# A change to a kernel

A Trainium2 kernel in raw Bass. Each change is traced through the code before it is run; then its result is given, and at the end why.

## The inputs

From the reference program:

~~~python
kernel_name = 'mk_adaln_d2_jaxref_r8_97fc39'
~~~

The reference program's inputs, by name, type and shape:

~~~text
L0_attn_x: float32 [4, 1024, 128]
L0_attn_norm1_g: float32 [128]
L0_attn_norm1_b: float32 [128]
L0_attn_qkv_w: float32 [384, 128]
L0_attn_proj_w: float32 [128, 128]
L0_attn_proj_b: float32 [128]
L0_attn_norm2_g: float32 [128]
L0_attn_norm2_b: float32 [128]
L0_attn_fc1_w: float32 [512, 128]
L0_attn_fc1_b: float32 [512]
L0_attn_fc2_w: float32 [128, 512]
L0_attn_fc2_b: float32 [128]
L0_ffn_shared_up: float32 [2, 64, 128]
L0_ffn_shared_down: float32 [2, 128, 64]
L0_ffn_routed_up: float32 [16, 64, 128]
L0_ffn_routed_down: float32 [16, 128, 64]
L0_ffn_router_w: float32 [16, 128]
L0_c: float32 [4, 128]
L0_wmod: float32 [128, 768]
L1_attn_ln_gamma: float32 [128]
L1_attn_ln_beta: float32 [128]
L1_attn_Wq: float32 [128, 1024]
L1_attn_Wk: float32 [128, 1024]
L1_attn_Wv: float32 [128, 1024]
L1_attn_Wo: float32 [1024, 128]
L1_ffn_gate_W: float32 [8, 128]
L1_ffn_w1_e: float32 [8, 128, 512]
L1_ffn_w3_e: float32 [8, 128, 512]
L1_ffn_w2_e: float32 [8, 512, 128]
L1_ffn_w1_s: float32 [8, 128, 64]
L1_ffn_w3_s: float32 [8, 128, 64]
L1_ffn_w2_s: float32 [8, 64, 128]
L1_c: float32 [4, 128]
L1_wmod: float32 [128, 768]
~~~

## The kernel

This version passes the check below. Parts that the changes do not touch are left out, as marked.

~~~python
from contextlib import ExitStack
import numpy as np
import concourse.bass as bass
from concourse import mybir
F32 = mybir.dt.float32
F32R = mybir.dt.float32r
BF16 = mybir.dt.bfloat16
I32 = mybir.dt.int32
ACT = mybir.ActivationFunctionType
ALU = mybir.AluOpType
AX = mybir.AxisListType
B, N, D = 4, 1024, 128
T = N // 128
HALF = 512
NHALF = N // HALF
TPH = T // NHALF
# ... lines 17 to 19 left out
HID = 512
FC = HID // 128
# ... lines 22 to 24 left out
PAIRS = H1 // 2
# ... lines 26 to 32 left out
MODS = 6
# ... lines 34 to 68 left out
def constants():
# ... lines 70 to 75 left out
    for k in range(CH0 - 1):
        for part in range(3):
            c[part * GW + 2 * k, C_SELB + 128 * k:C_SELB + 128 * k + 64] = 1
            c[part * GW + 2 * k + 1, C_SELB + 128 * k + 64:C_SELB + 128 * k + 128] = 1
# ... lines 80 to 89 left out
    for t in range(T):
        cols = slice(C_AUXQ + 128 * t, C_AUXQ + 128 * t + 128)
# ... lines 92 to 106 left out
LN_ORDER, NORM_ORDER, TURN_ORDER, COPY_ORDER = [], [], [], []
for b_ in range(B):
    behind_ = b_ > 0
    LN_ORDER += [f"c0{b_ - 1}"] * behind_ + [f"a2{b_}"] + [f"c1{b_ - 1}"] * behind_ + [f"b0{b_}"]
    NORM_ORDER += [f"a2{b_}"] + [f"c0{b_ - 1}", f"c1{b_ - 1}"] * behind_ + [f"b0{b_}"]
    TURN_ORDER += [f"a1{b_}", f"a2{b_}"] + [f"c1{b_ - 1}"] * behind_ + [f"b0{b_}"]
    COPY_ORDER += [f"a1{b_}", f"a2{b_}", f"b0{b_}"]
LN_ORDER += [f"c0{B - 1}", f"c1{B - 1}"]
NORM_ORDER += [f"c0{B - 1}", f"c1{B - 1}"]
TURN_ORDER += [f"c1{B - 1}"]
for order_ in (LN_ORDER, NORM_ORDER, TURN_ORDER, COPY_ORDER):
    order_ += [f"d{b_}" for b_ in range(B)]
LN_TAGS = {tag: i for i, tag in enumerate(LN_ORDER)}
NORM_TAGS = {tag: i for i, tag in enumerate(NORM_ORDER)}
TR_TAGS = {tag: i for i, tag in enumerate(TURN_ORDER)}
# ... lines 122 to 128 stand in the diff
BATCH_SEMS = (
    ["ln_moments", "ln_eps", "ln_rstd", "ln_norm", "modulated", "turned", "hT_dve", "hT_act",
     "mod_in", "vec_copied", "next_mod", "h_free",
      "f_moments", "f_eps", "f_rstd", "f_h", "f_xn", "wfc2_scaled", "wdown_scaled"]
    + ["q0_mm", "k0_mm", "q0_min", "k0_min", "q0_exp", "k0_exp", "q0_done", "k0_done", "v0_copied",
       "kv_mm", "kv_masked", "ks_masked", "num_mm", "v0_ones", "den_eps", "den_inv", "o0_tok", "o0_turned", "o0_done", "o0_done_a",
       "proj_mm", "h_bias", "x1_done", "x1_bias", "fc1_mm", "fc1_act", "fc2_mm", "x1_scaled", "x_ready", "xa_done"]
    + [f"{t}_{n}" for t in ("rb",) for n in ("mm", "sub", "exp", "steps", "lo", "turned", "rows")]
# ... lines 137 to 144 left out
def network(nc, a):
# ... lines 146 to 152 left out
    with ctx:
        def sb(name, shape, dt=F32):
            return ctx.enter_context(nc.sbuf_tensor(name, shape, dt))
        S = {n: ctx.enter_context(nc.semaphore(n)) for n in BATCH_SEMS}
# ... lines 157 to 162 left out
        E = {**{f"t_out{i}": S[n] for i, n in enumerate(("wh_in0", "wh_in1", "wv_in", "hT_in")[:YBUF])}, **{f"m_y_in{b}": S[n] for b, n in enumerate(("aux_in0", "aux_in1", "tab_in0", "tab_in1"))}, "w_hi": S["vec_copied"], "w_lo": S["h_free"], "t_lo": S["xd_done"], "w_copy": S["next_mod"], "t_turned": S["turned"], "t_T": S["hT_act"], "t_w1": S["w1_mm"], "t_w3": S["w3_mm"], "t_silu": S["silu_done"],
             "c_kept": S["ydT_copied"], "t_gate": S["gates"], "t_idx": S["dests"], "t_gu": S["gu_done"], "t_gu_turned": S["yd_turned"], "t_guT": S["hT_dve"],
             "t_down": S["downd_mm"], "t_y": S["ydT_copied"], "m_x_in": S["mod_in"],
             "m_sum": S["x1_done"], "m_scaled": S["x1_scaled"], "m_done": S["x_ready"], "m_out": S["next_mod"]}
        wqkv0 = sb("wqkv0", [128, 3 * D])
# ... lines 168 to 176 left out
        vecs = sb("vecs", [128, 4 + FC + 2])
        biasb = sb("biasb", [128, 2, D])
# ... lines 179 to 193 left out
        xs = sb("xs", [128, B, N])
        xn = sb("xn", [128, T, D])
        hT = sb("hT", [128, N])
        big = sb("big", [128, 4 + RING, N])
        A = big[:, 0:8, :]
# ... lines 199 to 252 left out
        P = ctx.enter_context(nc.psum_tensor("P", [128, 8, HALF], F32))
        def tok_(t):
            return t.rearrange("p (t d) -> p t d", d=D)
        v0x = A[:, 4:6, :].rearrange("p a b -> p (a b)")[:, 0:T * (D + 1)].rearrange("p (t c) -> p t c", c=D + 1)
# ... lines 257 to 274 left out
        MG = (FC + CH0) * D
        modg = pflat[:, MG:MG + 2 * B * D].rearrange("p (b m d) -> p b m d", m=2, d=D)
# ... lines 277 to 295 left out
        def banks(i, n=2, rows=slice(0, 128)):
            return P[rows, i:i + n, :].rearrange("p a b -> p (a b)")
        def tiles(i):
            return P[:, i:i + 2, :].rearrange("p a (t d) -> p (a t) d", d=D)
        def half(t, i):
            return t[:, i * HALF:(i + 1) * HALF]
        def tok(t):
            return t.rearrange("p (t d) -> p t d", d=D)
        def over(v, shape):
            return v.unsqueeze(1).to_broadcast(shape)
# ... lines 306 to 308 left out
        def bank_t(i, t):
            return P[:, i + t // TPH, (t % TPH) * D:(t % TPH + 1) * D]
# ... lines 311 to 322 left out
        def _(sp):
            sp.dma_start(cT[:, :, :], a["cT"]).then_inc(G["modw_in"], 16)
            sp.dma_start(tok(xs[:, 0, :]), a["x"][0]).then_inc(G["x_in"], 16)
# ... lines 326 to 359 left out
            sp.sem_inc(S["mod_in"], 1)
            sp.wait_ge(G["x_in"], 16)
            for b in range(1, B):
                sp.dma_start(tok(xs[:, b, :]), a["x"][b]).then_inc(G["x_in"], 16)
# ... lines 364 to 391 left out
            sp.dma_start(tail, over(empty[:, 0:rest // 4], [128, 4, rest // 4])).then_inc(G["filled"], 16)
# ... lines 393 to 403 left out
            for i, part in enumerate((whigh, wraw)):
                sp.dma_start(wparts[i].rearrange("g p c -> p g c"), part.bitcast(F32).rearrange("p (g c) -> p g c", c=2 * DH1)).then_inc(G["wparts_out"], 16)
            for b in range(B):
                part = blank[:, b * quarter * chunk:(b + 1) * quarter * chunk].rearrange("p (a c) -> p a c", c=chunk)
                sp.dma_start(part, over(empty, [128, quarter, chunk])).then_inc(G["filled"], 16)
                if b == B - 1:
                    sp.wait_ge(S["up_mm"], EACH["up_mm"] * B)
                    sp.dma_start(hT[:, :], hkeep[0]).then_inc(S["hT_in"], 16)
# ... lines 412 to 424 left out
            def next_pair(p, g, new_batch=None, qk=True):
# ... lines 426 to 439 left out
                if new_batch is not None:
                    sp.dma_start(hT[:, :], hkeep[(new_batch + 1) % B]).then_inc(S["hT_in"], 16)
# ... lines 442 to 503 left out
            for b in range(B):
                for c in range(K1N):
                    rows = yrows[c * NTOK + b * N:c * NTOK + (b + 1) * N, :].rearrange("(t p) d -> p t d", p=128)
                    sp.dma_start(tok(big[:, 2 * b + c, :]), rows).then_inc(E[f"m_y_in{b}"], 16)
            for b in range(B):
                sp.wait_ge(E["m_done"], b + 1)
                sp.dma_start(a["out"][b], tok(xs[:, b, :])).then_inc(E["m_out"], 16)
# ... lines 511 to 514 left out
        def _(pool):
# ... lines 516 to 536 left out
            def scale(b, out, w, m, sem):
                pool.tensor_tensor(out, w, over(modg[:, b, m, :], list(w.shape)), ALU.mult).then_inc(S[sem], 1)
            def inverse_root(tag, halves=range(NHALF)):
                s = tag[0] == "c"
                for i in halves:
                    ts = slice(i * TPH, (i + 1) * TPH)
                    pool.wait_ge(S["ln_eps"], NHALF * LN_TAGS[tag] + i + 1)
                    pool.tensor_tensor(rstds[s][:, ts], vepss[s][:, ts], halfneg[:, ts], ALU.pow).then_inc(S["ln_rstd"], 1)
            def scaled_out(s, n):
                pool.wait_ge(S["s_inv"], (n + 1) * NINV)
                pool.wait_ge(S["o_copied"], n + 1 + COPIED_AT)
                pool.tensor_tensor(ohead[s], ohead[s], sinv[s][:, :], ALU.mult).then_inc(S["o_scaled"], 1)
            def add_head(s, n, behind=True, tiles_=range(1, T)):
                for j in tiles_:
                    if behind and j == T - 2:
                        scaled_out(1 - s, n - 1)
                    k = T * n + j
                    pool.wait_ge(S["exp_done"], k + 1 + EXP_AT)
                    if j == 1:
                        pool.wait_ge(S["sum_mm"], n - 1 + SUM_AT)
                        pool.tensor_tensor(psum8[s][:, :], pfull[:, 0, :], pfull[:, 1, :], ALU.add).then_inc(S["p_added"], 1)
# ... lines 558 to 563 stand in the diff
            pool.wait_ge(S["mod_in"], 1)
            pool.wait_ge(G["wfc_in"], 16)
            scale(0, wfc2s, wfc2[:, :, :], 0, "wfc2_scaled")
            pool.wait_ge(G["weights_in"], W_UP)
            scale(0, wdowns, wdown[:, :, :], 1, "wdown_scaled")
            for b in range(B):
# ... lines 570 to 575 stand in the diff
                if b + 1 < B:
                    pool.wait_ge(S["fc2_mm"], EACH["fc2_mm"] * (b + 1))
                    scale(b + 1, wfc2s, wfc2[:, :, :], 0, "wfc2_scaled")
                    for q in range(4):
                        front_root(b, q, 1)
                        front_root(b, q, 2)
                    pool.wait_ge(S["downb_end"], EACH["downb_end"] * (b + 1))
                    scale(b + 1, wdowns, wdown[:, :, :], 1, "wdown_scaled")
# ... lines 584 to 588 left out
            pool.wait_ge(S["x1_done"], EACH["x1_done"] * B)
# ... lines 590 to 598 left out
            def first_pairs(b, behind, pairs=PAIRS - 2):
# ... lines 600 to 606 left out
                pool.tensor_tensor(wos[:, :, :], wo[:, :, :], over(modwo[:, b, :], [128, PAIRS, D]), ALU.mult).then_inc(S["wo_ok"], 1)
# ... lines 608 to 655 left out
            for b in range(B):
# ... lines 657 to 663 left out
                for t in range(1, T):
                    scatter(b, t)
                    if b == 0 and t == TPH - 1:
# ... lines 667 to 671 left out
            with pool.Fori(0, NSTEP // GROUP) as r:
                for j in range(GROUP):
# ... lines 674 to 676 left out
                    pool.indirect_dma_start(yrows, bass.IndirectOffsetOnAxis(tidx[:, j % YBUF:j % YBUF + 1], 0), xn[:, j % YBUF, :], None).then_inc(E[f"t_out{j % YBUF}"], 16)
        @block.vector
        def _(dve):
            tens = [128, T, D]
            def half_stats(tag, i, src):
                s = tag[0] == "c"
                for t in range(i * TPH, (i + 1) * TPH):
                    dve.bn_stats(statss[s][:, t, :], src[:, t, :]).then_inc(S["ln_moments"], 1)
            def half_moments(tag, i, src, stats_too=True):
# ... lines 686 to 689 left out
                dve.wait_ge(S["ln_moments"], (2 * nth + 1) * TPH)
                for t in range(i * TPH, (i + 1) * TPH):
                    dve.bn_aggr(mvs[s][:, t, :], statss[s][:, t, :]).then_inc(S["ln_moments"], 1)
                dve.wait_ge(S["ln_moments"], (2 * nth + 2) * TPH)
                ts = slice(i * TPH, (i + 1) * TPH)
                dve.tensor_scalar(vepss[s][:, ts], mvs[s][:, ts, 1], EPS_LN, None, ALU.add).then_inc(S["ln_eps"], 1)
            def half_norm(tag, i, src, dst):
                s = tag[0] == "c"
                dve.wait_ge(S["ln_rstd"], NHALF * LN_TAGS[tag] + i + 1)
                for t in range(i * TPH, (i + 1) * TPH):
                    dve.tensor_scalar(dst[:, t, :], src[:, t, :], mvs[s][:, t, 0:1], rstds[s][:, t:t + 1],
                                      ALU.subtract, ALU.mult).then_inc(S["ln_norm"], 1)
            def residual(b, dst, bank, src, i, sem):
                ts = slice(i * TPH, (i + 1) * TPH)
# ... lines 704 to 711 stand in the diff
                dve.wait_ge(S[f"{tag}_mm"], b + 1)
                dve.tensor_reduce(rmax[:, 0, :], logits, AX.X, ALU.max).then_inc(S[f"{tag}_steps"], 1)
                dve.wait_ge(S[f"{tag}_steps"], steps + 1)
                dve.tensor_tensor(rlog[:, :, 0:n], logits, col(rmax[:, 0, :], n), ALU.subtract).then_inc(S[f"{tag}_sub"], 1)
                dve.wait_ge(S[f"{tag}_exp"], b + 1)
                dve.tensor_reduce(rmax[:, 1, :], rexp[:, :, 0:n], AX.X, ALU.add).then_inc(S[f"{tag}_steps"], 1)
# ... lines 718 to 721 left out
                dve.scalar_tensor_tensor(pr[:, :, 0:n], rexp[:, :, 0:n], factor, col(rmax[:, 2, :], n),
                                         ALU.mult, ALU.mult).then_inc(S[f"{tag}_steps"], 1)
# ... lines 724 to 732 left out
                dve.scalar_tensor_tensor(gate[:, 0, :, 0:n], hit[:, :, 0:n], -2.0, pr[:, :, 0:n],
                                         ALU.is_lt, ALU.mult).then_inc(S[f"{tag}_steps"], 1)
# ... lines 735 to 754 left out
            def scaled(b, dst, src, r, nth, sem):
                dve.wait_ge(S["f_rstd"], EACH["f_rstd"] * (b + 1) + 2 * r + nth)
                for i in range(2):
                    dve.tensor_scalar(dst[:, 2 * r + i, :], src[:, 2 * r + i, :], mv[:, i, 0:1], rstd[:, i:i + 1],
                                      ALU.subtract, ALU.mult).then_inc(S[sem], 1)
            def front(b, r, part, xnext):
                if part == 0:
                    moments(b, xnext, r, 1)
                elif part == 1:
                    scaled(b, h, xnext, r, 1, "f_h")
                    for step, (m, op) in enumerate(((1, ALU.mult), (0, ALU.add))):
# ... lines 766 to 769 left out
                elif part == 2:
                    dve.wait_ge(S["f_h"], EACH["f_h"] * (b + 1) + 6 * r + 6)
                    moments(b, h, r, 2)
                else:
                    scaled(b, xn, h, r, 2, "f_xn")
# ... lines 775 to 782 left out
            def first_norm(dst, src, nth, sem):
                dve.wait_ge(S["f_rstd"], nth)
                for t in range(T):
                    dve.tensor_scalar(dst[:, t, :], src[:, t, :], mv[:, t, 0:1], rstd[:, t:t + 1],
                                      ALU.subtract, ALU.mult).then_inc(S[sem], 1)
# ... lines 788 to 793 left out
            dve.scalar_tensor_tensor(h[:, :, :], over(P[:, 4, D:2 * D], tens), 1.0, h[:, :, :], ALU.add, ALU.mult).then_inc(S["f_h"], 1)
            dve.wait_ge(S["f_h"], T + 1)
            dve.tensor_tensor(h[:, :, :], h[:, :, :], over(P[:, 4, 0:D], tens), ALU.add).then_inc(S["f_h"], 1)
# ... lines 797 to 803 left out
            dve.scalar_tensor_tensor(tmp, gs, -1.0, gs, ALU.mult, ALU.max).then_inc(G["mod_abs"], 1)
            dve.tensor_scalar(sg, gs, 0.0, 2.0, ALU.is_ge, ALU.mult).then_inc(G["mod_abs"], 1)
# ... lines 806 to 808 left out
            dve.scalar_tensor_tensor(gs, sg, -1.0, tmp, ALU.add, ALU.mult).then_inc(G["mod_sgn"], 1)
# ... lines 810 to 814 left out
            def set_constants():
# ... lines 816 to 820 left out
                for s in range(2):
                    dve.tensor_copy(Qa[s][64:96, :], auxq_in[0:32, :]).then_inc(G["set_done"], 1)
                    dve.tensor_scalar(Ka[s][96:128, :], auxq_in[32:64, :], 0.0, 1.0, ALU.mult, ALU.add).then_inc(G["set_done"], 1)
            def set_modT():
# ... lines 825 to 827 left out
                dve.scalar_tensor_tensor(tmpT, gT, -1.0, gT, ALU.mult, ALU.max).then_inc(G["modT_copied"], 1)
                dve.tensor_scalar(sgT, gT, 0.0, 2.0, ALU.is_ge, ALU.mult).then_inc(G["modT_copied"], 1)
# ... lines 830 to 833 left out
                dve.tensor_tensor(gT, tmpT, sgT, ALU.mult).then_inc(G["modT_copied"], 1)
# ... lines 835 to 845 left out
            def c_second(b, halves=range(NHALF)):
                part = [128, TPH, D]
                for i in halves:
                    ts = slice(i * TPH, (i + 1) * TPH)
                    dve.wait_ge(S["ln_norm"], NORM_TAGS[f"c0{b}"] * T + (i + 1) * TPH)
                    dve.tensor_tensor(hcs[b][:, ts, :], xcs[b][:, ts, :], over(modc[b][:, 1, :], part), ALU.mult).then_inc(S["modulated"], 1)
                    dve.wait_ge(S["modulated"], EACH["modulated"] * b + 2 * i + 1)
                    dve.tensor_tensor(hcs[b][:, ts, :], hcs[b][:, ts, :], over(modc[b][:, 0, :], part), ALU.add).then_inc(S["modulated"], 1)
# ... lines 854 to 867 left out
            def add_out(m, i, bank=5):
                part = xs[:, m // PAIRS, i * HALF:(i + 1) * HALF]
                dve.wait_ge(S["wo_mm"], 2 * m + i + 1 + WO_AT)
                dve.tensor_tensor(part, P[:, bank, :], part, ALU.add).then_inc(S["x_added"], 1)
            def q_low(s, n, i, bank=5):
                dve.wait_ge(S["q_hi"], 2 * n + i + 1)
                dve.tensor_tensor(half(Qb[s][0:64, :], i), P[0:64, bank, :], half(Qa[s][0:64, :], i).bitcast(F32), ALU.subtract).then_inc(S["q_lo"], 1)
            def k_low(s, n, i, bank=5):
                dve.wait_ge(S["k_hi"], 2 * n + i + 1)
                dve.tensor_tensor(half(Kb[s][64:128, :], i), P[64:128, bank, :], half(Ka[s][0:64, :], i).bitcast(F32), ALU.subtract).then_inc(S["k_lo"], 1)
# ... lines 878 to 902 left out
            def bias(s, n, j):
                block = P[:, 2 * (j % 2) + j // TPH, j % TPH * 128:(j % TPH + 1) * 128]
                dve.wait_ge(S["st_mine"], T * n + j + 1)
                dve.tensor_tensor(block, block, near[s][:, ZERO:ZERO + 128], ALU.add).then_inc(S["biased"], 1)
            def head(p, s, ahead=2, behind=2):
# ... lines 908 to 914 left out
                bias(s, n, 0)
                maxima((1, 0))
                bias(s, n, 1)
# ... lines 918 to 921 left out
                bias(s, n, 2)
                maxima((2, 1))
                bias(s, n, 3)
                maxima((3, 0), (3, 1))
                bias(s, n, 4)
# ... lines 927 to 929 left out
                bias(s, n, 5)
# ... lines 931 to 934 left out
                bias(s, n, 6)
# ... lines 936 to 939 left out
                bias(s, n, 7)
# ... lines 941 to 957 left out
            for b in range(B):
                x = tok(xs[:, b, :])
                if b == 0:
                    dve.wait_ge(G["weights_in"], W_EARLY)
                hT_half(f"a1{b}", 6, vecs[:, 0:1], vecs[:, 1:2])
                if b == 0:
                    set_constants()
# ... lines 965 to 983 stand in the diff
                if b == 0:
                    dve.wait_ge(G["weights_in"], W_PROJ)
                dve.tensor_tensor(h[:, :, :], h[:, :, :], over(biasb[:, 0, :], tens), ALU.add).then_inc(S["h_bias"], 1)
                if b > 0:
                    half_moments(f"c0{b - 1}", 1, tok(xs[:, b - 1, :]), False)
                for i in range(NHALF):
                    ts, hs = slice(i * TPH, (i + 1) * TPH), slice(i * TPH * H0, (i + 1) * TPH * H0)
                    dve.wait_ge(S["num_mm"], EACH["num_mm"] * b + (i + 1) * TPH)
                    dve.tensor_scalar(A[:, 1, hs].rearrange("p (t h) -> p t h", h=H0), onum[:, ts, D:D + H0], EPS_ATTN, None, ALU.add).then_inc(S["den_eps"], 1)
                    dve.wait_ge(S["den_eps"], EACH["den_eps"] * b + i + 1)
                    dve.reciprocal(A[:, 3, hs], A[:, 1, hs]).then_inc(S["den_inv"], 1)
                    dve.wait_ge(S["den_inv"], EACH["den_inv"] * b + i + 1)
                    z = A[:, 3, hs].rearrange("p (t h) -> p t h", h=H0).unsqueeze(3).to_broadcast([128, TPH, H0, DH0])
                    dve.tensor_tensor(half(o0, i).rearrange("p (t h e) -> p t h e", h=H0, e=DH0),
                                      onum[:, ts, 0:D].rearrange("p t (h e) -> p t h e", e=DH0), z, ALU.mult).then_inc(S["o0_tok"], 1)
                dve.wait_ge(S["o0_turned"], EACH["o0_turned"] * b + 1)
                dve.tensor_copy(half(A[:, 7, :], 0), P[:, 6, :]).then_inc(S["o0_done"], 1)
                x1 = tok(A[:, 6, :])
                dve.wait_ge(S["h_bias"], b + 1)
                for i in range(NHALF):
                    dve.wait_ge(S["proj_mm"], EACH["proj_mm"] * b + (i + 1) * TPH)
                    residual(b, x1, 4, h, i, "x1_done")
                    half_moments(f"a2{b}", i, x1)
                for i in range(NHALF):
                    half_norm(f"a2{b}", i, x1, xn)
                hT_half(f"a2{b}", 0, vecs[:, 2:3], vecs[:, 3:4])
                if b == 1:
# ... lines 1011 to 1022 stand in the diff
                for i in range(NHALF):
# ... lines 1024 to 1031 stand in the diff
                    q_low(0, 0, 0, 6)
                    k_low(0, 0, 0, 6)
                if b == 0:
                    dve.wait_ge(G["x_in"], 16 * B)
                for u in range(NHALF, CH0 * NHALF):
                    dve.wait_ge(S["up_act"], EACH["up_act"] * b + u + 1)
                    dve.wait_ge(S["bcb_mm"], EACH["bcb_mm"] * b + u - NHALF + 1)
                    if u - NHALF >= 4:
                        dve.wait_ge(S["downb_mm"], EACH["downb_mm"] * b + u - 4 + 1)
                    ga_ = A[:, 2 + (u % 4) // 2, (u % 2) * HALF:(u % 2 + 1) * HALF]
                    ac_ = A[:, (u % 4) // 2, (u % 2) * HALF:(u % 2 + 1) * HALF]
                    dve.tensor_tensor(ga_, P[:, 5 + u % 2, :], ac_, ALU.mult).then_inc(S["up_gated"], 1)
                    if b + 1 < B:
                        front(b, (u - NHALF) // 4, (u - NHALF) % 4, tok(xs[:, b + 1, :]))
# ... lines 1046 to 1057 left out
            bias(0, 0, 0)
            bias(0, 0, 1)
            c_moments(B - 1, 0)
            bias(0, 0, 2)
# ... lines 1062 to 1064 left out
            bias(0, 0, 3)
            c_first(B - 1)
            max_half(1, 1, 0, 0)
            bias(0, 0, 4)
            c_second(B - 1, (0,))
            max_half(1, 1, 0, 1)
            bias(0, 0, 5)
            c_second(B - 1, (1,))
            max_half(1, 1, 1, 0)
            bias(0, 0, 6)
            c_third(B - 1)
            max_half(1, 1, 1, 1)
            bias(0, 0, 7)
# ... lines 1078 to 1199 left out
            def unit(b, u):
# ... lines 1201 to 1205 left out
                dve.scalar_tensor_tensor(half(gus[b], i), half(silu, i), 0.5 / E1, P[:, 4 + i, :], ALU.mult, ALU.mult).then_inc(S["gu_done"], 1)
            def turned_in(b):
                dve.wait_ge(S["turned"], NHALF * TR_TAGS[f"d{b}"] + 1)
                dve.tensor_scalar(half(hTs[b % 2], 0), P[:, 6, :], modT[:, MODS + 4, b:b + 1], modT[:, MODS + 3, b:b + 1], ALU.mult, ALU.add).then_inc(S["hT_dve"], 1)
# ... lines 1210 to 1216 left out
            def payload(b):
                dve.wait_ge(S["turned"], NHALF * TR_TAGS[f"d{b}"] + 2)
                dve.tensor_tensor(rows_d[b], rows_d[b], over(modd[:, b, 1, :], tens), ALU.mult).then_inc(S["h_rows"], 1)
                dve.wait_ge(S["h_rows"], 2 * b + 1)
                dve.tensor_tensor(rows_d[b], rows_d[b], over(modd[:, b, 0, :], tens), ALU.add).then_inc(S["h_rows"], 1)
            def add_out_of(b):
                x = tok(xs[:, b, :])
                dve.wait_ge(S["yd_turned"], b + 1)
                dve.tensor_tensor(x[:, :, :], tiles(0), x[:, :, :], ALU.add).then_inc(S["xd_done"], 1)
# ... lines 1226 to 1330 left out
            def tile_gu(r, j, kr):
# ... lines 1332 to 1340 left out
                dve.scalar_tensor_tensor(half(gu, i), half(silu, i), tgate[:, j % YBUF:j % YBUF + 1], P[:, 2 + i, :], ALU.mult, ALU.mult).then_inc(E["t_gu"], 1)
            def tile_out(r, j, kr):
# ... lines 1343 to 1345 left out
                dve.tensor_copy(xn[:, j % YBUF, :], P[:, 7, 0:D]).then_inc(E["t_y"], 1)
# ... lines 1347 to 1364 left out
            for b in range(B):
                ya, yb = tok(big[:, 2 * b, :]), tok(big[:, 2 * b + 1, :])
# ... lines 1367 to 1370 left out
                dve.tensor_tensor(ya, ya, over(modb[:, b, :], tens), ALU.mult).then_inc(E["m_scaled"], 1)
                dve.wait_ge(E["m_scaled"], b + 1)
                xb = tok(xs[:, b, :])
                dve.tensor_tensor(xb, xb, ya, ALU.add).then_inc(E["m_done"], 1)
        @block.scalar
        def _(act):
            act.wait_ge(G["modw_in"], 32)
            act.activation(csb, cT[:, 0, 0:1].to_broadcast([128, 128]), ACT.Silu).then_inc(G["c_silu"], 1)
            act.activation(cs[:, :, :], cT[:, :, :], ACT.Silu).then_inc(G["c_silu"], 1)
            act.wait_ge(G["mod_mm"], 1)
            act.activation(modrow, P[0:B, 0:3, :].rearrange("p a b -> p (a b)"), ACT.Copy).then_inc(G["mod_abs"], 1)
            act.wait_ge(G["modT_mm"], 1)
# ... lines 1383 to 1390 stand in the diff
                    act.wait_ge(S["turned"], NHALF * TR_TAGS[f"c1{b}"] + i + 1)
                    act.activation(half(kept[b], i), P[:, (6 if b < B - 1 else 0) + i, :], ACT.Identity, bias=vecs[:, 5 + FC:6 + FC], scale=vecs[:, 4 + FC:5 + FC]).then_inc(E["c_kept"], 1)
            def values(p, r):
                act.wait_ge(S["v_mm"], 2 * p + r + 1)
                if not isinstance(p, int) or p > 0:
                    act.wait_ge(S["pv_done"], T * (2 * p - 1) + (r + 1) * TPH + PV_AT)
                else:
                    act.wait_ge(S["h_part_ok"], 2)
                act.activation(V1[:, r * TPH:(r + 1) * TPH, :, :], vpsum, ACT.Copy).then_inc(S["v_in"], 1)
            def q_high(s, n, i, bank=5):
# ... lines 1401 to 1403 left out
                act.activation(half(Qa[s][0:64, :], i), P[0:64, bank, :], ACT.Copy).then_inc(S["q_hi"], 1)
            def k_high(s, n, i, bank=5):
                act.activation(half(Ka[s][0:64, :], i), P[64:128, bank, :], ACT.Copy).then_inc(S["k_hi"], 1)
            def q_again(s, n):
                act.wait_ge(S["q_hi"], 2 * n + 2)
                act.activation(Qb[s][64:128, :], Qa[s][0:64, :].bitcast(F32), ACT.Copy).then_inc(S["q_dup"], 1)
            def k_again(s, n):
                act.wait_ge(S["k_hi"], 2 * n + 2)
                act.activation(Kb[s][0:64, :], Ka[s][0:64, :].bitcast(F32), ACT.Copy).then_inc(S["k_dup"], 1)
            def sums(s, n, bank=5):
                act.wait_ge(S["sum_mm"], n + 1 + SUM_AT)
                act.wait_ge(S["o_norm"], 2 * n - 2 + NORM_AT)
                act.activation(sinv[s][:, :], P[:, bank, :], ACT.Copy).then_inc(S["s_copied"], 1)
            def exps(n, j):
# ... lines 1418 to 1422 left out
                act.activation(pfull[:, j, :], banks(2 * (j % 2)), ACT.Exp, scale=DH1 ** -0.5).then_inc(S["exp_done"], 1)
            def outputs(s, n):
                act.wait_ge(S["pv_done"], (n + 1) * T + PV_AT)
                act.wait_ge(S["o_norm"], 2 * n - 2 + NORM_AT)
                act.activation(ohead[s], P[:, 4, :], ACT.Copy).then_inc(S["o_copied"], 1)
            def turned_out(s, n, m, i):
# ... lines 1429 to 1431 left out
                act.activation(half(oT[64 * s:64 * s + 64, :], i), ohead[s][64 * i:64 * i + 64, :], ACT.Copy).then_inc(S["o_norm"], 1)
# ... lines 1433 to 1460 left out
                if ahead == 2:
                    q_again(s, n + 2)
                if behind:
                    turned_out(o, n - 1, p - 1 if s == 0 else p, 0)
            act.sem_inc(S["exp_done"], EXP_AT)
            act.sem_inc(S["o_copied"], COPIED_AT)
# ... lines 1467 to 1476 stand in the diff
                        act.activation(whigh[:, i * N:(i + 1) * N], wraw[:, i * N:(i + 1) * N].bitcast(F32), ACT.Copy).then_inc(S["wh_parts"], 1)
                act.wait_ge(S["o0_turned"], EACH["o0_turned"] * b + 2)
# ... lines 1479 to 1485 stand in the diff
                    c_copies(b - 1)
                else:
                    act.wait_ge(G["modT_copied"], 7)
                    act.wait_ge(G["set_done"], NSET)
                hT_half(f"b0{b}", 2, modT[:, 4, b:b + 1], modT[:, 3, b:b + 1])
                act.wait_ge(S["rb_sub"], b + 1)
                act.activation(rexp[:, :, 0:E0], rlog[:, :, 0:E0], ACT.Exp).then_inc(S["rb_exp"], 1)
# ... lines 1493 to 1495 left out
                for u in range(CH0 * NHALF):
# ... lines 1497 to 1502 left out
                    act.activation(A[:, (u % 4) // 2, (u % 2) * HALF:(u % 2 + 1) * HALF], P[:, 2 + u % 3, :], ACT.Gelu).then_inc(S["up_act"], 1)
# ... lines 1504 to 1538 left out
            def weights_high(e):
                if e == 0:
                    act.wait_ge(G["we_in"], 16 * E1)
                act.activation(whi[:, e, :], wexp[:, e, 0:2 * F1], ACT.Copy).then_inc(E["w_hi"], 1)
            def weights_copy(e):
# ... lines 1544 to 1547 left out
                act.activation(banks(6), wexp[:, e, 0:2 * F1], ACT.Copy).then_inc(E["w_copy"], 1)
            def turned_in(b):
                act.wait_ge(S["turned"], NHALF * TR_TAGS[f"d{b}"] + 2)
                act.activation(half(hTs[b % 2], 1), P[:, 7, :], ACT.Identity, bias=modT[:, MODS + 3, b:b + 1], scale=modT[:, MODS + 4, b:b + 1]).then_inc(S["hT_act"], 1)
            def route_exp(b):
                act.wait_ge(S["rd_sub"], b + 1)
                act.activation(rexp[:, :, 0:E1], rlog[:, :, 0:E1], ACT.Exp).then_inc(S["rd_exp"], 1)
# ... lines 1555 to 1567 left out
            for b in range(B):
                ahead = b + 1 < B
                for u in range(UNITS):
# ... lines 1571 to 1574 left out
                    act.activation(half(silu, u % 2), P[:, 2 + u % 2, :], ACT.Silu).then_inc(S["silu_done"], 1)
# ... lines 1576 to 1591 left out
                act.activation(hTs[b % 2], banks(0), ACT.Copy, scale=modT[:, MODS + 5, b:b + 1]).then_inc(S["ydT_copied"], 1)
            end_batch(act, -1)
            def tile_T(r, j, kr):
# ... lines 1595 to 1598 left out
                act.activation(xhi[:, j % 4, :], P[:, 5, 0:128], ACT.Copy).then_inc(E["t_T"], 1)
            def tile_silu(r, j, kr):
# ... lines 1601 to 1604 left out
                act.activation(half(silu, j % 2), P[:, j % 2, :], ACT.Silu).then_inc(E["t_silu"], 1)
            def tile_guT(r, j, kr):
# ... lines 1607 to 1610 left out
                act.activation(half(hT, j % 2), P[:, 4, :], ACT.Copy).then_inc(E["t_guT"], 1)
# ... lines 1612 to 1628 left out
        def _(pe):
# ... lines 1630 to 1634 left out
            for i, l in ((0, 0), (1, 0), (1, 1), (2, 1)):
                lo, hi = max(i * HALF, l * MODS * D), min((i + 1) * HALF, (l + 1) * MODS * D)
                mm = pe.matmul(P[0:B, i, lo - i * HALF:hi - i * HALF], cs[:, l, :], wmod[:, lo:hi], start=True, stop=True)
            mm.then_inc(G["mod_mm"], 1)
            for m in range(2 * MODS):
                mm = pe.matmul(P[:, 3, m * B:(m + 1) * B], wmod[:, m * D:(m + 1) * D], cs[:, m // MODS, :], start=True, stop=True)
            mm.then_inc(G["modT_mm"], 1)
# ... lines 1642 to 1645 left out
            def turn(tag, bank, src=xn, between=0):
                for t in range(T):
# ... lines 1648 to 1654 left out
                    if t % TPH == TPH - 1:
                        tr.then_inc(S["turned"], 1)
            def copied(tag):
                pe.wait_ge(S["hT_dve"], COPY_TAGS[tag] + 1)
                pe.wait_ge(S["hT_act"], COPY_TAGS[tag] + 1)
            def tile(t_, t):
                return t_[:, t * 128:(t + 1) * 128]
            def route(tag, n, w, bank):
                for t in range(T):
                    mm = pe.matmul(P[:, bank, t * n:(t + 1) * n], tile(hT, t), w, start=True, stop=True)
                mm.then_inc(S[f"{tag}_mm"], 1)
# ... lines 1666 to 1679 left out
            def project_v(p, r):
# ... lines 1681 to 1690 left out
                for t in range(TPH):
                    mm = pe.matmul(P[:, 5, t * D:(t + 1) * D], tile(hT, r * TPH + t), wv[:, :, :], start=True, stop=True)
                mm.then_inc(S["v_mm"], 1)
            def project_qk(s, n, i):
# ... lines 1695 to 1707 left out
                pe.matmul(P[:, 5, :], wqk_lo[s][:, :], half(h_hi, i), start=False, stop=True).then_inc(S["qk_mm"], 1)
            def early_qk(s, i, bank):
# ... lines 1710 to 1715 left out
                pe.matmul(P[:, bank, :], wfirst[:, s, :], half(hTc, i), start=True, stop=True).then_inc(S["qk_mm"], 1)
            def early_max(k):
# ... lines 1718 to 1726 left out
                pe.matmul(P[:, early_bank(k), :], tile(Qa[0][0:MROW, :], t), half(Ka[0][0:MROW, :], i), start=True, stop=True).then_inc(S["max_mm"], 1)
            def max_half(s, n, t, i):
# ... lines 1729 to 1734 left out
                pe.matmul(P[:, 6 + i, :], tile(Qa[s][0:MROW, :], t), half(Ka[s][0:MROW, :], i), start=True, stop=True).then_inc(S["max_mm"], 1)
            def scores(s, n, j):
# ... lines 1737 to 1745 left out
                for i in (mine, 1 - mine):
                    pe.matmul(P[:, bank + i, :], tile(Ka[s][0:KEXACT, :], j), half(Qa[s][0:KEXACT, :], i), start=True, stop=False)
                    mm = pe.matmul(P[:, bank + i, :], tile(Kb[s], j), half(Qb[s], i), start=False, stop=True)
                    if i == mine:
                        mm.then_inc(S["st_mine"], 1)
                mm.then_inc(S["st_mm"], 1)
            def weigh(s, n, p, j):
                pe.wait_ge(S["exp_done"], T * n + j + 1 + EXP_AT)
                if j % TPH == 0:
                    pe.wait_ge(S["v_in"], 2 * p + j // TPH + 1)
                if j == 0:
                    pe.wait_ge(S["o_copied"], n + COPIED_AT)
                for i in range(NHALF):
                    mm = pe.matmul(P[64 * i:64 * i + 64, 4, :], V1[:, j, s, :], half(pfull[:, j, :], i), start=(j == 0), stop=(j == T - 1))
                mm.then_inc(S["pv_done"], 1)
            def sum_head(s, n, bank=5):
                pe.wait_ge(S["p_added"], (T - 1) * (n + 1) + ADD_AT)
                for i in range(NHALF):
                    mm = pe.matmul(P[64 * i:64 * i + 64, bank, :], ones[:, :], half(psum8[s], i), start=True, stop=True)
                mm.then_inc(S["sum_mm"], 1)
            def out_proj(m, i, bank=5):
# ... lines 1767 to 1771 left out
                for t in range(TPH):
                    mm = pe.matmul(P[:, bank, t * D:(t + 1) * D], tile(oT, i * TPH + t), wos[:, m % PAIRS, :], start=True, stop=True)
                mm.then_inc(S["wo_mm"], 1)
# ... lines 1775 to 1840 left out
            def up(b, u):
                if u >= 3:
                    pe.wait_ge(S["up_act"], EACH["up_act"] * b + u - 2)
                pe.matmul(P[:, 2 + u % 3, :], wup[:, u // NHALF, :], half(hT, u % 2), start=True, stop=True).then_inc(S["up_mm"], 1)
            def spread(b, u):
                if u - NHALF >= 2:
                    pe.wait_ge(S["up_gated"], EACH["up_gated"] * b + u - NHALF - 1)
                pe.matmul(P[:, 5 + u % 2, :], selb[:, u // NHALF - 1, :], half(grows, u % 2), start=True, stop=True).then_inc(S["bcb_mm"], 1)
            def down(b, u):
# ... lines 1850 to 1853 left out
                f = A[:, (0 if u < NHALF else 2) + (u % 4) // 2, (u % 2) * HALF:(u % 2 + 1) * HALF]
                for t in range(TPH):
                    mm = pe.matmul(bank_t(0, u % 2 * TPH + t), tile(f, t), wdowns[:, u // NHALF, :],
                                   start=False, stop=False)
                mm.then_inc(S["downb_mm"], 1)
            pe.wait_ge(S["v0_ones"], 1)
            for b in range(B):
                if b > 0:
# ... lines 1862 to 1885 stand in the diff
                    keep_busy(4, 3 if i == 0 and b > 0 else 2)
                    pe.wait_ge(S["o0_tok"], EACH["o0_tok"] * b + i + 1)
                    for t in range(i * TPH, (i + 1) * TPH):
                        tr = pe.transpose(bank_t(6, t), tile(o0, t), identf[:, :])
                    tr.then_inc(S["o0_turned"], 1)
                if b == 0:
                    pe.wait_ge(G["weights_in"], W_PROJ)
                for t in range(T):
                    pe.wait_ge(S["o0_done" if t < TPH else "o0_done_a"], b + 1)
                    pe.matmul(bank_t(4, t), tile(A[:, 7, :], t), wproj[:, :], start=True, stop=True).then_inc(S["proj_mm"], 1)
# ... lines 1896 to 1912 stand in the diff
                if b > 0:
                    turn(f"c1{b - 1}", 6, xc)
                keep_busy(2, 10 if b == 0 else 6)
                turn(f"b0{b}", 2, between=4)
                keep_busy(4, 5)
                copied(f"b0{b}")
# ... lines 1919 to 2003 left out
            def turn_in(b):
                for t in range(T):
                    pe.wait_ge(S["ln_norm"], NORM_TAGS[f"d{b}"] * T + t + 1)
                    tr = pe.transpose(bank_t(6, t), rows_d[b][:, t, :], identf[:, :])
                    if t % TPH == TPH - 1:
                        tr.then_inc(S["turned"], 1)
            def route_in(b):
                copied(f"d{b}")
                for t in range(T):
                    mm = pe.matmul(P[:, 6, t * E1:(t + 1) * E1], tile(hTs[b % 2], t), wgate[:, :], start=True, stop=True)
                mm.then_inc(S["rd_mm"], 1)
            def unit(b, u):
# ... lines 2016 to 2018 left out
                pe.matmul(P[:, 2 + i, :], wsh[:, c:c + 128], half(hTs[b % 2], i), start=True, stop=True).then_inc(S["w1_mm"], 1)
# ... lines 2020 to 2025 left out
                pe.matmul(P[:, 4 + i, :], wsh[:, F1 + c:F1 + c + 128], half(hTs[b % 2], i), start=True, stop=True).then_inc(S["w3_mm"], 1)
# ... lines 2027 to 2107 left out
            def tile_up(r, j, kr, e):
# ... lines 2109 to 2117 left out
                up(i, slice(0, F1)).then_inc(E["t_w1"], 1)
# ... lines 2119 to 2129 left out
            def tile_down(r, j, kr, e):
# ... lines 2131 to 2134 left out
                for c in range(FCH):
                    mm = pe.matmul(P[:, 7, 0:D], hT[:, j % 2 * HALF + c * 128:j % 2 * HALF + (c + 1) * 128], wexp[:, e, 2 * F1 + c * 128:2 * F1 + (c + 1) * 128],
# ... lines 2137 to 2203 left out
~~~

## The check

Each version is built for the chip and then run in the instruction-level simulator with its race detector on. The run must end, and the outputs must be finite and agree with the reference within bounds. A version can fail by a data race, a semaphore race, a deadlock, NaN or inf, wrong values, a read of memory that it has not written, or a refusal by the build. The simulator fills memory that was never written with NaN and refuses most reads of bytes that still belong to an earlier tile.

## Change 1, to the kernel above

~~~diff
--- before.py
+++ after.py
@@ -122,7 +122,7 @@
 COPY_TAGS = {tag: i for i, tag in enumerate(COPY_ORDER)}
 YD_AT = NHALF * B
 EACH = {"f_moments": 32, "f_eps": 8, "f_rstd": 8, "f_h": 24, "f_xn": 8, "rb_steps": 9 + 2 * T,
-        "k0_mm": T, "q0_mm": NHALF, "num_mm": T, "den_eps": NHALF, "den_inv": NHALF, "o0_tok": NHALF, "o0_turned": NHALF,
+        "k0_mm": 2 * NHALF, "q0_mm": NHALF, **{n: NHALF for n in ("k0_min", "k0_exp", "k0_done", "v0_copied", "q0_min", "q0_exp", "q0_done")}, "num_mm": T, "den_eps": NHALF, "den_inv": NHALF, "o0_tok": NHALF, "o0_turned": NHALF,
         "proj_mm": T, "x1_done": NHALF, "fc1_mm": FC * NHALF, "fc1_act": FC * NHALF, "fc2_mm": T, "xa_done": NHALF,
         "up_mm": CH0 * NHALF, "up_act": CH0 * NHALF, "bcb_mm": (CH0 - 1) * NHALF, "up_gated": (CH0 - 1) * NHALF,
         "downb_mm": CH0 * NHALF, "downb_end": NHALF, "xb_done": NHALF, "modulated": 2 * NHALF}
@@ -558,6 +558,14 @@
                     else:
                         pool.wait_ge(S["p_added"], (T - 1) * n + j - 1 + ADD_AT)
                         pool.tensor_tensor(psum8[s][:, :], psum8[s][:, :], pfull[:, j % RING, :], ALU.add).then_inc(S["p_added"], 1)
+            def x1_to_x(b):
+                x1b, tens = tok(A[:, 7, :]), [128, T, D]
+                pool.wait_ge(S["x1_done"], EACH["x1_done"] * (b + 1))
+                pool.tensor_tensor(x1b, tok(A[:, 6, :]), over(biasb[:, 1, :], tens), ALU.add).then_inc(S["x1_bias"], 1)
+                pool.wait_ge(S["x1_bias"], b + 1)
+                pool.tensor_tensor(x1b, x1b, over(modg[:, b, 0, :], tens), ALU.mult).then_inc(S["x1_scaled"], 1)
+                pool.wait_ge(S["x1_scaled"], b + 1)
+                pool.tensor_tensor(tok(xs[:, b, :]), tok(xs[:, b, :]), x1b, ALU.add).then_inc(S["x_ready"], 1)
             pool.sem_inc(S["p_added"], ADD_AT)
             pool.sem_inc(S["sum_mm"], SUM_AT)
             pool.memset(v0x[:, :, D:D + 1], 1.0).then_inc(S["v0_ones"], 1)
@@ -570,6 +578,7 @@
                 if b > 0:
                     inverse_root(f"c0{b - 1}")
                 inverse_root(f"a2{b}")
+                x1_to_x(b)
                 if b > 0:
                     inverse_root(f"c1{b - 1}")
                 inverse_root(f"b0{b}")
@@ -704,8 +713,8 @@
                 dve.tensor_tensor(dst[:, ts, :], P[:, bank + i, :].rearrange("p (t d) -> p t d", d=D), src[:, ts, :], ALU.add).then_inc(S[sem], 1)
                 dve.wait_ge(S[sem], EACH[sem] * b + i + 1)
             def hT_half(tag, bank, scale, bias):
-                dve.wait_ge(S["turned"], NHALF * TR_TAGS[tag] + 1)
-                dve.tensor_scalar(half(hT, 0), P[:, bank, :], scale, bias, ALU.mult, ALU.add).then_inc(S["hT_dve"], 1)
+                dve.wait_ge(S["turned"], NHALF * TR_TAGS[tag] + 2)
+                dve.tensor_scalar(half(hT, 1), P[:, bank + 1, :], scale, bias, ALU.mult, ALU.add).then_inc(S["hT_dve"], 1)
             def router(b, tag, n, k, bank, bank2, table, factor):
                 steps = EACH["rb_steps"] * b
                 logits = P[:, bank, 0:T * n].rearrange("p (t e) -> p t e", e=n)
@@ -965,19 +974,33 @@
                     set_modT()
                 if b > 0:
                     c_residual(b - 1)
+                kpsum = tiles(2)
+                def k_min(i):
+                    ts = slice(i * TPH, (i + 1) * TPH)
+                    dve.wait_ge(S["k0_mm"], EACH["k0_mm"] * b + 2 * i + 1)
+                    dve.tensor_scalar(tok(A[:, 2, :])[:, ts, :], kpsum[:, ts, :], 0.0, None, ALU.min).then_inc(S["k0_min"], 1)
+                def k_done(i):
+                    ts = slice(i * TPH, (i + 1) * TPH)
+                    dve.wait_ge(S["k0_exp"], EACH["k0_exp"] * b + i + 1)
+                    dve.scalar_tensor_tensor(tok(A[:, 2, :])[:, ts, :], kpsum[:, ts, :], 0.0, tok(A[:, 3, :])[:, ts, :], ALU.max, ALU.add).then_inc(S["k0_done"], 1)
+                def q_min(i):
+                    dve.wait_ge(S["q0_mm"], EACH["q0_mm"] * b + i + 1)
+                    dve.tensor_scalar(half(A[:, 0, :], i), P[:, i, :], 0.0, None, ALU.min).then_inc(S["q0_min"], 1)
+                def q_done(i):
+                    dve.wait_ge(S["q0_exp"], EACH["q0_exp"] * b + i + 1)
+                    dve.scalar_tensor_tensor(half(A[:, 0, :], i), P[:, i, :], 0.0, half(A[:, 1, :], i), ALU.max, ALU.add).then_inc(S["q0_done"], 1)
+                k_min(0)
+                if b > 0:
                     c_moments(b - 1, 0)
-                kpsum = P[:, 2:6, :].rearrange("p a (t c) -> p (a t) c", c=2 * D)
-                dve.wait_ge(S["k0_mm"], EACH["k0_mm"] * (b + 1))
-                dve.tensor_scalar(tok(A[:, 2, :]), kpsum[:, :, 0:D], 0.0, None, ALU.min).then_inc(S["k0_min"], 1)
-                dve.tensor_copy(v0x[:, :, 0:D], kpsum[:, :, D:2 * D]).then_inc(S["v0_copied"], 1)
-                dve.wait_ge(S["k0_exp"], b + 1)
-                dve.scalar_tensor_tensor(tok(A[:, 2, :]), kpsum[:, :, 0:D], 0.0, tok(A[:, 3, :]), ALU.max, ALU.add).then_inc(S["k0_done"], 1)
-                dve.wait_ge(S["q0_mm"], EACH["q0_mm"] * (b + 1))
-                dve.tensor_scalar(A[:, 0, :], banks(0), 0.0, None, ALU.min).then_inc(S["q0_min"], 1)
+                k_min(1)
+                k_done(0)
+                k_done(1)
+                q_min(0)
+                q_min(1)
                 if b > 0:
                     half_stats(f"c0{b - 1}", 1, tok(xs[:, b - 1, :]))
-                dve.wait_ge(S["q0_exp"], b + 1)
-                dve.scalar_tensor_tensor(A[:, 0, :], banks(0), 0.0, A[:, 1, :], ALU.max, ALU.add).then_inc(S["q0_done"], 1)
+                q_done(0)
+                q_done(1)
                 dve.wait_ge(S["kv_mm"], b + 1)
                 dve.tensor_scalar(kvs[:, D:D + H0], by_head, P[:, 6, D:D + 1], None, ALU.mult).then_inc(S["ks_masked"], 1)
                 dve.tensor_tensor(kvs[:, 0:D], P[:, 6, 0:D], mask[:, :], ALU.mult).then_inc(S["kv_masked"], 1)
@@ -1011,12 +1034,6 @@
                     dve.wait_ge(S["wh_parts"], 2)
                     for i in range(2):
                         dve.tensor_tensor(wraw[:, i * N:(i + 1) * N], wraw[:, i * N:(i + 1) * N].bitcast(F32), whigh[:, i * N:(i + 1) * N].bitcast(F32), ALU.subtract).then_inc(S["wh_parts"], 1)
-                dve.tensor_tensor(tok(A[:, 7, :]), tok(A[:, 6, :]), over(biasb[:, 1, :], tens), ALU.add).then_inc(S["x1_bias"], 1)
-                dve.wait_ge(S["x1_bias"], b + 1)
-                dve.wait_ge(S["mod_in"], 1)
-                dve.tensor_tensor(tok(A[:, 7, :]), tok(A[:, 7, :]), over(modg[:, b, 0, :], tens), ALU.mult).then_inc(S["x1_scaled"], 1)
-                dve.wait_ge(S["x1_scaled"], b + 1)
-                dve.tensor_tensor(x[:, :, :], x[:, :, :], tok(A[:, 7, :]), ALU.add).then_inc(S["x_ready"], 1)
                 if b > 0:
                     c_norms(b - 1)
                 dve.wait_ge(S["x_ready"], b + 1)
@@ -1024,8 +1041,9 @@
                     dve.wait_ge(S["fc2_mm"], EACH["fc2_mm"] * b + (i + 1) * TPH)
                     residual(b, x, 4, x, i, "xa_done")
                     half_moments(f"b0{b}", i, x)
-                for i in range(NHALF):
-                    half_norm(f"b0{b}", i, x, xn)
+                    if i > 0:
+                        for r in range(NHALF):
+                            half_norm(f"b0{b}", r, x, xn)
                 hT_half(f"b0{b}", 2, modT[:, 4, b:b + 1], modT[:, 3, b:b + 1])
                 router(b, "rb", E0, K0, 5, 7, 0, 1.0)
                 if b == B - 1:
@@ -1383,8 +1401,8 @@
             act.activation(modT[:, :, :], P[:, 3, 0:2 * MODS * B].rearrange("p (m b) -> p m b", b=B), ACT.Copy).then_inc(G["modT_copied"], 1)
             act.wait_ge(G["weights_in"], W_EARLY)
             def hT_half(tag, bank, scale, bias):
-                act.wait_ge(S["turned"], NHALF * TR_TAGS[tag] + 2)
-                act.activation(half(hT, 1), P[:, bank + 1, :], ACT.Identity, bias=bias, scale=scale).then_inc(S["hT_act"], 1)
+                act.wait_ge(S["turned"], NHALF * TR_TAGS[tag] + 1)
+                act.activation(half(hT, 0), P[:, bank, :], ACT.Identity, bias=bias, scale=scale).then_inc(S["hT_act"], 1)
             def c_copies(b):
                 act.wait_ge(G["h_kept"], 16 * b + 16)
                 for i in range(NHALF):
@@ -1467,10 +1485,17 @@
             act.sem_inc(S["o_norm"], NORM_AT)
             for b in range(B):
                 hT_half(f"a1{b}", 6, vecs[:, 0:1], vecs[:, 1:2])
-                act.wait_ge(S["k0_min"], b + 1)
-                act.activation(A[:, 3, :], A[:, 2, :], ACT.Exp).then_inc(S["k0_exp"], 1)
-                act.wait_ge(S["q0_min"], b + 1)
-                act.activation(A[:, 1, :], A[:, 0, :], ACT.Exp).then_inc(S["q0_exp"], 1)
+                for i in range(NHALF):
+                    act.wait_ge(S["k0_min"], EACH["k0_min"] * b + i + 1)
+                    act.activation(half(A[:, 3, :], i), half(A[:, 2, :], i), ACT.Exp).then_inc(S["k0_exp"], 1)
+                    act.wait_ge(S["k0_mm"], EACH["k0_mm"] * b + 2 * i + 2)
+                    if b == 0 and i == 0:
+                        act.wait_ge(S["v0_ones"], 1)
+                    ts = slice(i * TPH, (i + 1) * TPH)
+                    act.activation(v0x[:, ts, 0:D], tiles(4)[:, ts, :], ACT.Copy).then_inc(S["v0_copied"], 1)
+                for i in range(NHALF):
+                    act.wait_ge(S["q0_min"], EACH["q0_min"] * b + i + 1)
+                    act.activation(half(A[:, 1, :], i), half(A[:, 0, :], i), ACT.Exp).then_inc(S["q0_exp"], 1)
                 if b == 1:
                     act.wait_ge(G["wraw_in"], 64)
                     for i in range(2):
@@ -1479,7 +1504,7 @@
                 act.activation(half(A[:, 7, :], 1), P[:, 7, :], ACT.Copy).then_inc(S["o0_done_a"], 1)
                 hT_half(f"a2{b}", 0, vecs[:, 2:3], vecs[:, 3:4])
                 for u in range(FC * NHALF):
-                    c, i = u // NHALF, u % NHALF
+                    c, i = u % FC, u // FC
                     act.wait_ge(S["fc1_mm"], EACH["fc1_mm"] * b + u + 1)
                     act.activation(half(A[:, c, :], i), P[:, 2 + u % 2, :], ACT.Gelu, bias=vecs[:, 4 + c:5 + c]).then_inc(S["fc1_act"], 1)
                 if b > 0:
@@ -1862,24 +1887,27 @@
                     pe.wait_ge(S["f_xn"], EACH["f_xn"] * (b + 1))
                 turn(f"a1{b}", 6)
                 keep_busy(2, 6)
-                copied(f"a1{b}")
-                for t in range(T):
-                    pe.matmul(P[:, 2 + t // 2, (t % 2) * 2 * D:(t % 2 + 1) * 2 * D], tile(hT, t), wqkv0[:, D:3 * D],
-                              start=True, stop=True).then_inc(S["k0_mm"], 1)
+                for i in range(NHALF):
+                    pe.wait_ge(S["hT_dve" if i else "hT_act"], COPY_TAGS[f"a1{b}"] + 1)
+                    for part in range(1, 3):
+                        for t in range(i * TPH, (i + 1) * TPH):
+                            mm = pe.matmul(bank_t(2 * part, t), tile(hT, t), wqkv0[:, part * D:(part + 1) * D], start=True, stop=True)
+                        mm.then_inc(S["k0_mm"], 1)
                 if b > 0:
                     pe.wait_ge(S["xb_done"], EACH["xb_done"] * b)
                 for i in range(NHALF):
                     pe.matmul(P[:, i, :], wqkv0[:, 0:D], half(hT, i), start=True, stop=True).then_inc(S["q0_mm"], 1)
                 keep_busy(7, 6)
-                pe.wait_ge(S["v0_copied"], b + 1)
-                pe.wait_ge(S["k0_done"], b + 1)
                 for t in range(T):
+                    if t % TPH == 0:
+                        pe.wait_ge(S["v0_copied"], EACH["v0_copied"] * b + t // TPH + 1)
+                        pe.wait_ge(S["k0_done"], EACH["k0_done"] * b + t // TPH + 1)
                     mm = pe.matmul(P[:, 6, 0:D + 1], tile(A[:, 2, :], t), v0x[:, t, :], start=(t == 0), stop=(t == T - 1))
                 mm.then_inc(S["kv_mm"], 1)
                 keep_busy(5, 5)
-                pe.wait_ge(S["q0_done"], b + 1)
                 pe.wait_ge(S["ks_masked"], b + 1)
                 pe.wait_ge(S["kv_masked"], b + 1)
+                pe.wait_ge(S["q0_done"], EACH["q0_done"] * b + NHALF)
                 for t in range(T):
                     pe.matmul(onum[:, t, 0:D + H0], tile(A[:, 0, :], t), kvs, start=True, stop=True).then_inc(S["num_mm"], 1)
                 for i in range(NHALF):
@@ -1896,17 +1924,20 @@
                 keep_busy(2, 14)
                 turn(f"a2{b}", 0)
                 keep_busy(2, 4)
-                copied(f"a2{b}")
+                pe.wait_ge(S["hT_act"], COPY_TAGS[f"a2{b}"] + 1)
                 if b == 0:
                     pe.wait_ge(G["wfc_in"], 16)
                 for u in range(FC * NHALF):
-                    c, i = u // NHALF, u % NHALF
+                    c, i = u % FC, u // FC
+                    if u == FC:
+                        pe.wait_ge(S["hT_dve"], COPY_TAGS[f"a2{b}"] + 1)
                     if u >= 2:
                         pe.wait_ge(S["fc1_act"], EACH["fc1_act"] * b + u - 1)
                     pe.matmul(P[:, 2 + u % 2, :], wfc1[:, c * 128:(c + 1) * 128], half(hT, i), start=True, stop=True).then_inc(S["fc1_mm"], 1)
-                pe.wait_ge(S["fc1_act"], EACH["fc1_act"] * (b + 1))
                 pe.wait_ge(S["wfc2_scaled"], b + 1)
                 for t in range(T):
+                    if t % TPH == 0:
+                        pe.wait_ge(S["fc1_act"], EACH["fc1_act"] * b + (t // TPH + 1) * FC)
                     for c in range(FC):
                         mm = pe.matmul(bank_t(4, t), tile(A[:, c, :], t), wfc2s[:, c, :], start=(c == 0), stop=(c == FC - 1))
                     mm.then_inc(S["fc2_mm"], 1)
~~~

### Trace

1. Hunks in order.
- EACH: `k0_mm` becomes 2*NHALF = 4; seven k/q/v counters get NHALF = 2 per batch.
- Pool gains `x1_to_x`: reads A6, `biasb`, `modg`; writes A7 and `xs[:, b, :]`; semaphores x1_bias, x1_scaled, x_ready.
- It is called after `inverse_root(f"a2{b}")`.
- `hT_half` swaps engines: DVE takes half 1 from bank+1, ACT half 0 from bank.
- DVE k/q work is split by halves; the V copy leaves DVE.
- DVE x1 block is removed; the b0 `half_norm` loop is nested under `i > 0`.
- ACT: exps by halves, V copies, fc1 order changed.
- PE: K into banks 2,3 and V into 4,5; waits by half; fc1 reordered.

2. Counts. In batch b PE increments k0_mm after K0, V0, K1, V1: values 4b+1 to 4b+4. `k_min(i)` waits 4b+2i+1: 4b+1 and 4b+3, the K halves. ACT waits `EACH["k0_mm"] * b + 2 * i + 2`: 4b+2 and 4b+4, the V halves. For b=3 these are 13, 15 and 14, 16. k0_min, k0_exp, k0_done, v0_copied and the q counters rise by 2 per batch, and each printed wait uses 2b+i+1 or 2b+2. All agree.

3. Layout of K and V. `bank_t(2 * part, t)` puts K tiles 0-3 in bank 2, 4-7 in bank 3; V in 4 and 5. `tiles(2)` and `tiles(4)` view the same banks with eight 128-wide tiles. Weights are columns D:2D and 2D:3D, as the old 256-wide slice had them. Every matmul is start and stop, so the clearing of has_written bits costs nothing.

4. hT swap. Is half 0 read before ACT writes it? PE waits `"hT_dve" if i else "hT_act"`: i=0 reads tiles 0-3 after ACT, i=1 tiles 4-7 after DVE. Q comes after both. In fc1, u=0..3 use half 0 after hT_act; `if u == FC` waits for hT_dve before half 1. b0 still uses `copied`. Old readers of hT (the router and up, then k/v/q, then fc1) are PE instructions ahead of the transposes that raise `turned`; the Trainium skill's TensorE page says matmuls complete in program order, so the new write cannot pass them. ACT waits turned+1, when its bank is complete and PE has gone on to bank+1.

5. Do banks 2-5 still have readers when K and V are written with only hT_act in hand? At i=0 the targets are banks 2 and 4. Bank 2 already took `keep_busy(2, 6)` before the old wait. Bank 4 in a previous batch was read by ACT's Gelu of `up`, and ACT's hT_half comes after that on a strict FIFO; DVE's earlier xa reads of bank 4 fed b0's norm, turn and routing, which precede up. At b=0 DVE reads `P[:, 4, 0:D]` for h; xn, which the turn needs, derives from h. Bank 5, with its DVE gating reads, is written at i=1 after hT_dve, behind them. The preloop lines 797-803 are not printed.

6. ACT against DVE and PE in PSUM. The Trainium skill's PSUM page makes any two engines on one bank and quadrant an error. K banks 2,3 are read by DVE alone, V banks 4,5 by ACT alone; while bank 2 or 4 is read PE is in 3, 5, 0, 1, 6 or 7. `keep_busy(7, 6)` follows hT_dve, the new reader of bank 7. kv into bank 6 follows hT_act. `keep_busy(5, 5)` follows both v0_copied waits (t=0 and t=4), and onum writing follows k0_done, v0_copied and q0_done complete. No overlap appears.

7. SBUF for the k/q path. `k_min(0)` writes A2 half 0 after K0, so earlier `down` reads by PE are over. ACT's exp into A3 waits k0_min; `k_done` overwrites A2 only after k0_exp, when ACT's read is over. The q chain is the same on A0 and A1. v0x: ACT writes columns 0:D, Pool's ones lie at column D, and ACT waits v0_ones at b=0. Its reuse in batch b+1 follows k0_mm, after the old kv matmuls. kv at t=0 waits half 0 of both, at t=4 half 1.

8. Deadlock through the interleaving? DVE: k_min(0), c_moments, k_min(1), k_done(0), k_done(1), q_min. ACT: exp0, V0, exp1, V1, q exps. exp1 needs k_min(1), behind c_moments, which in the old order ran while ACT was still stopped at k0_min, so it needs no later ACT work. q0_mm needs xb_done from c_residual, ahead of k_min(0). No cycle.

9. Pool block: legality and order. `modg` is already a Pool operand in `scale`, so it lies outside PSUM; A, xs and biasb are SBUF. Pool instructions do not order themselves across cores; here each dependent step waits x1_bias b+1, then x1_scaled b+1.
Is A7 free? x1_done at 2b+2 follows proj_mm at all 8 tiles, the readers of A7. Is biasb loaded? DVE passed `W_PROJ` and read it before x1_done. mod_in: Pool waits it before the loop.

10. xs[:, b]. Its loads and front reads precede xn, the turn and thus x1_done. Other touches: c0 stats use b-1, front uses b+1. DVE keeps `dve.wait_ge(S["x_ready"], b + 1)` before `residual(b, x, 4, x, ...)`. In the batch loop A6 is rewritten only in the next batch, after that wait; meanwhile DVE's a2 work only reads it. The removed DVE mod_in wait: later modc users follow x_ready, which Pool raises after mod_in. Pool's later inverse roots c1 and b0 wait behind x1_to_x, which needs only x1_done, already due before a2's ln_eps. No cycle.

11. fc1/fc2. c = u%4, i = u//4: u=0 gives (0,0), u=3 (3,0), u=4 (0,1), u=7 (3,1), equal on both engines. Banks 2+u%2 wait fc1_act 8b+u-1, which frees the buffer of u-2. fc2 tiles 0-3 read half 0 after 8b+4, tiles 4-7 after 8b+8: exactly the acts of that half. Banks 4,5 were read by x1's residual, done before a2's turn. Turn b0 into banks 2,3 follows the 8b+8 wait. ACT's writes to A1 and A3 follow o0_tok, the last DVE use of den.

12. The nested half_norm runs once at i=1 for r=0,1: the same order as before, both halves' moments first.

13. Weighing: no fault found in printed lines. The riskiest new access is Pool's update of `xs[:, b, :]`, closed by the x1_done wait before it and the x_ready wait after it; next is V into bank 4 on hT_act alone. What remains open is only unprinted preloop and semaphore reset code. Forecast: the version should pass.

Verdict before the run: it passes the check (chance of passing: 85 in 100).

### Result

The version passed the check.

## Why change 1 passed

A near version failed with a data race:

~~~text
PsumBankConflict: PSUM bank conflict (core 0): DVE READ(P) and the earlier Activation READ(P) both use PSUM bank 2, partitions 0-31, and nothing orders them: the earlier instruction is Activation instruction #6 and engine DVE is only synchronized with Activation instructions through #5.
Prior Instruction I-7394 : ACT Activation wait:S[v0_ones]>=1 out=[dt.float32@big_set+4096:[[12288, 128], [129, 4], [1, 128]]] in=[dt.float32@P_set+1152:[[4096, 128], [256, 4], [1, 128]], 0, 1, 0] func=ActivationFunctionType.Copy  update:S[v0_copied]++1
[cut]
~~~

From that version to this one (the hunks that bear on the fault; one other is left out):

~~~diff
--- before.py
+++ after.py
@@ -975,13 +975,13 @@
                 if b > 0:
                     c_residual(b - 1)
-                kpsum = P[:, 2:6, :].rearrange("p a (t c) -> p (a t) c", c=2 * D)
+                kpsum = tiles(2)
                 def k_min(i):
                     ts = slice(i * TPH, (i + 1) * TPH)
-                    dve.wait_ge(S["k0_mm"], EACH["k0_mm"] * b + (i + 1) * TPH)
-                    dve.tensor_scalar(tok(A[:, 2, :])[:, ts, :], kpsum[:, ts, 0:D], 0.0, None, ALU.min).then_inc(S["k0_min"], 1)
+                    dve.wait_ge(S["k0_mm"], EACH["k0_mm"] * b + 2 * i + 1)
+                    dve.tensor_scalar(tok(A[:, 2, :])[:, ts, :], kpsum[:, ts, :], 0.0, None, ALU.min).then_inc(S["k0_min"], 1)
                 def k_done(i):
                     ts = slice(i * TPH, (i + 1) * TPH)
                     dve.wait_ge(S["k0_exp"], EACH["k0_exp"] * b + i + 1)
-                    dve.scalar_tensor_tensor(tok(A[:, 2, :])[:, ts, :], kpsum[:, ts, 0:D], 0.0, tok(A[:, 3, :])[:, ts, :], ALU.max, ALU.add).then_inc(S["k0_done"], 1)
+                    dve.scalar_tensor_tensor(tok(A[:, 2, :])[:, ts, :], kpsum[:, ts, :], 0.0, tok(A[:, 3, :])[:, ts, :], ALU.max, ALU.add).then_inc(S["k0_done"], 1)
                 def q_min(i):
                     dve.wait_ge(S["q0_mm"], EACH["q0_mm"] * b + i + 1)
@@ -1487,11 +1487,11 @@
                 hT_half(f"a1{b}", 6, vecs[:, 0:1], vecs[:, 1:2])
                 for i in range(NHALF):
-                    act.wait_ge(S["k0_mm"], EACH["k0_mm"] * b + (i + 1) * TPH)
+                    act.wait_ge(S["k0_min"], EACH["k0_min"] * b + i + 1)
+                    act.activation(half(A[:, 3, :], i), half(A[:, 2, :], i), ACT.Exp).then_inc(S["k0_exp"], 1)
+                    act.wait_ge(S["k0_mm"], EACH["k0_mm"] * b + 2 * i + 2)
                     if b == 0 and i == 0:
                         act.wait_ge(S["v0_ones"], 1)
                     ts = slice(i * TPH, (i + 1) * TPH)
-                    act.activation(v0x[:, ts, 0:D], P[:, 2:6, :].rearrange("p a (t c) -> p (a t) c", c=2 * D)[:, ts, D:2 * D], ACT.Copy).then_inc(S["v0_copied"], 1)
-                    act.wait_ge(S["k0_min"], EACH["k0_min"] * b + i + 1)
-                    act.activation(half(A[:, 3, :], i), half(A[:, 2, :], i), ACT.Exp).then_inc(S["k0_exp"], 1)
+                    act.activation(v0x[:, ts, 0:D], tiles(4)[:, ts, :], ACT.Copy).then_inc(S["v0_copied"], 1)
                 for i in range(NHALF):
                     act.wait_ge(S["q0_min"], EACH["q0_min"] * b + i + 1)
@@ -1888,10 +1888,10 @@
                 turn(f"a1{b}", 6)
                 keep_busy(2, 6)
-                pe.wait_ge(S["hT_act"], COPY_TAGS[f"a1{b}"] + 1)
-                for t in range(T):
-                    if t == TPH:
-                        pe.wait_ge(S["hT_dve"], COPY_TAGS[f"a1{b}"] + 1)
-                    pe.matmul(P[:, 2 + t // 2, (t % 2) * 2 * D:(t % 2 + 1) * 2 * D], tile(hT, t), wqkv0[:, D:3 * D],
-                              start=True, stop=True).then_inc(S["k0_mm"], 1)
+                for i in range(NHALF):
+                    pe.wait_ge(S["hT_dve" if i else "hT_act"], COPY_TAGS[f"a1{b}"] + 1)
+                    for part in range(1, 3):
+                        for t in range(i * TPH, (i + 1) * TPH):
+                            mm = pe.matmul(bank_t(2 * part, t), tile(hT, t), wqkv0[:, part * D:(part + 1) * D], start=True, stop=True)
+                        mm.then_inc(S["k0_mm"], 1)
                 if b > 0:
                     pe.wait_ge(S["xb_done"], EACH["xb_done"] * b)
~~~

In the near version one matmul wrote K and V side by side, at `P[:, 2 + t // 2, ...]`, so tiles 0-3 of both lay in banks 2 and 3. ACT's V copy and DVE's `k_min(0)` each waited on `k0_mm`, and ACT's first copy also on Pool's `v0_ones`; neither waited on the other, so nothing ordered the two reads. The message prints the ACT copy: offset 1152 is bank 2, column 128, with four tiles 256 apart. It says only "DVE READ(P)" for the other side. `k_min(0)` is likely, since `k_done` waits `k0_exp`, which ACT raised after that copy.

The PSUM page states the deciding rule: two engines on one bank and quadrant at once collide, reads against reads and disjoint columns included. The message reports the same rule.

Now `bank_t(2 * part, t)` puts K in banks 2 and 3 and V in 4 and 5. `kpsum = tiles(2)` gives DVE only K's banks; `tiles(4)[:, ts, :]` gives ACT only V's. The copy may overlap `k_min` or `k_done` without sharing a bank. The new waits fit the order K0, V0, K1, V1: `2 * i + 1` for K and `2 * i + 2` for V. Each engine therefore reads a bank whose four matmuls are finished, while PE writes others.

On a chip the page has such reads end with status 1004 and mostly wrong data; the near version there is not run.

The trace in hindsight. The forecast was right. Step 6 decided it: "K banks 2,3 are read by DVE alone, V banks 4,5 by ACT alone" is the separation the near version lacked, and steps 2 and 3 support it with counts and layout that recount correctly.

One statement in step 6 is false: "while bank 2 or 4 is read PE is in 3, 5, 0, 1, 6 or 7". Once `k0_mm` reaches 4b+1, DVE may read bank 2 while PE writes V0 into bank 4, so 4 is missing. It does no harm, as ACT waits 4b+2.

Steps 5 and 8 leaned on the unprinted bodies of `keep_busy`, `c_moments` and `c_residual`, and step 5 on preloop lines. The pass settles those doubts for the simulator only.

To carry over. When work on one PSUM result is split between ACT and DVE, list the banks and quadrants each engine reads, not the columns; either give each engine its own banks or quadrants, or order the two reads.
